# A change to a kernel

A Trainium2 kernel in raw Bass for eight cores. Each change is traced through the code before it is run; then its result is given, and at the end why.

## The inputs

From the reference program:

~~~python
kernel_name = 'mk_conv_seq_d2_conv_nhwc256_r4_4aea4e'
~~~

The reference program's inputs, by name, type and shape, before any split over the cores:

~~~text
x: float32 [32, 56, 56, 64]
L0_conv_kernel: float32 [3, 3, 64]
L1_conv_afno_w1: float32 [2, 16, 4, 32]
L1_conv_afno_b1: float32 [2, 16, 32]
L1_conv_afno_w2: float32 [2, 16, 32, 4]
L1_conv_afno_b2: float32 [2, 16, 4]
L1_conv_wq: float32 [64, 64]
L1_conv_bq: float32 [64]
L1_conv_wk: float32 [64, 64]
L1_conv_bk: float32 [64]
L1_conv_wv: float32 [64, 64]
L1_conv_bv: float32 [64]
L1_conv_lnk_g: float32 [8, 8]
L1_conv_lnk_b: float32 [8, 8]
L1_conv_lnv_g: float32 [8, 8]
L1_conv_lnv_b: float32 [8, 8]
L1_conv_wo: float32 [64, 64]
L1_conv_bo: float32 [64]
L1_conv_w_up: float32 [512, 64]
L1_conv_b_up: float32 [512]
L1_conv_w_down: float32 [64, 512]
L1_conv_b_down: float32 [64]
L1_conv_n1_g: float32 [64]
L1_conv_n1_b: float32 [64]
L1_conv_n2_g: float32 [64]
L1_conv_n2_b: float32 [64]
L1_conv_n3_g: float32 [64]
L1_conv_n3_b: float32 [64]
~~~

## The kernel

This version passes the check below. Parts that the changes do not touch are left out, as marked.

~~~python
from contextlib import ExitStack
import numpy as np
import concourse.bass as bass
import concourse.mybir as mybir
F32 = mybir.dt.float32
I32 = mybir.dt.int32
ALU = mybir.AluOpType
ACT = mybir.ActivationFunctionType
AX_X = mybir.AxisListType.X
B, H, W, C = 32, 56, 56, 64
CORES = 8
BC = B // CORES
PAIRS = BC // 2
TOK = H * W
KW = W // 2 + 1
FREQ = KW * H
NB, EXP, HEADS = 16, 8, 8
BS, DH = C // NB, C // HEADS
# ... lines 19 to 21 left out
EPS, LAM = 1e-5, 0.01
P = 128
BANK = 512
T2 = 2 * W
NT = H // 2
CH = 8 * W
NCH = TOK // CH
QUARTERS = [(0, 7), (7, 7), (14, 7), (21, 8)]
ZT_ORDER = (0, 2, 1, 3, 4, 5, 6, 7)
KW_JOBS = [j for k, n in QUARTERS for j in ((k, 4), (k + 4, n - 4))]
assert sum(n for _, n in QUARTERS) == KW
STEPS = [(n, b) for n in range(len(QUARTERS)) for b in range(2)]
# ... lines 34 to 40 stand in the diff
KV_BANKS = (7, 0, 1, 2, 3, 4, 5)
VT_DVE = (1, 3)
LN1_FROM = NCH - 2
XT_BANK = 0
DOWN_BANKS = {False: (7, 6, 7, 6, 7, 0, 1), True: (7, 6, 7, 6, 7, 6, 7)}
UP_FIRST = [1, 2, 3, 4, 5, 6, 1, 2] + [3, 4, 5, 1, 2, 3, 4, 5]
def whole_chunks(final):
    return range(2, NCH if final else LN1_FROM)
def up_banks(final):
    down, banks = DOWN_BANKS[final], list(UP_FIRST)
    for c in whole_chunks(final):
        banks += [down[c - 1]] + [1 + (6 * (c - 2) + i) % 5 for i in range(6)] + [down[c]]
    return banks if final else banks + [4, 1, 2, 3, 4, 1, 2, 3] + [4, 1, 2, 3, 4, 7, 2, 3]
UP_BANKS = {final: up_banks(final) for final in (False, True)}
# ... lines 55 to 58 left out
NEXT_BANKS = (5, 6)
# ... lines 60 to 64 left out
DW = 2 * ZW
KP = (KW + 1) // 2
HS = 64
TAPS = [(dy, dx) for dy in range(3) for dx in range(3) if (dy, dx) != (1, 1)]
def constants():
# ... lines 70 to 96 left out
    def sum_to_first(n):
        rest, first = np.eye(n), np.zeros((n, n))
# ... lines 99 to 110 left out
def laid_out(w):
# ... lines 112 to 126 left out
    for n in range(NB):
        c, blk = n // 2, n % 2
        rows = slice(n * BS, (n + 1) * BS)
        cols = slice(n * BS - (c // 2) * 16, (n + 1) * BS - (c // 2) * 16)
# ... lines 131 to 174 left out
def build(nc, x, out, groups, places):
    ctx = ExitStack()
    with ctx:
        def sb(name, shape, dt=F32):
            return ctx.enter_context(nc.sbuf_tensor(name, shape, dt))
        stored = ctx.enter_context(nc.semaphore("stored"))
        sems = []
        def sem(name):
            s = ctx.enter_context(nc.semaphore(name))
            sems.append(s)
            return s
        big = sb("big", [P, 2 * 2 * UC * CH])
        used = groups["prep"].shape[1]
        group_sb = {"first": sb("first_w", list(groups["first"].shape)),
                    "second": sb("second_w", list(groups["second"].shape)), "kept": sb("kept_w", list(groups["kept"].shape)),
                    "prep": big[:, 0:used]}
        wt = {n: group_sb[group][0:shape[0], at:at + shape[1]] for n, (group, at, shape) in places.items()}
# ... lines 192 to 194 left out
        l1_w = sb("l1_w", [P, 2 * P])
        up_w = sb("up_w", [P, FF])
        col = {n: wt["w_cols"][:, i:i + 1] for i, n in enumerate(
            ["n1_g", "n1_b", "n2_g", "n2_b", "n3_g", "n3_b", "bq", "bk", "bv", "bo", "lnv_g", "lnv_b", "b_down"])}
        kv_w = sb("kv_w", [P, 2 * P])
        wo_v, wq_g, gc = sb("wo_v", [P, P]), sb("wq_g", [P, P]), sb("gc", [P, P])
        cb0, qb = sb("cb0", [P, 1]), sb("qb", [P, 1])
# ... lines 202 to 208 stand in the diff
        c1 = sb("c1", [P, NT * P])
        flat = sb("flat", [P, H * ZW])
        zw = flat[:, :].rearrange("p (k h r) -> p k h r", h=H, r=2)
        x3 = flat[:, 0:TOK]
        tk = sb("tk", [P, 2 * KP * P])
        tk_tile = tk[:, :].rearrange("p (t c) -> p t c", c=P)
        tk_part = tk[:, :].rearrange("p (k r c) -> p k r c", k=KP, c=P)
        parts = sb("parts", [P, 4 * FREQ])
        f_sb = parts[:, 0:2 * FREQ]
        f_mov = parts[:, 2 * FREQ:4 * FREQ].rearrange("p (b f) -> p b f", f=FREQ)
        ostage = sb("ostage", [P, TOK])
        diag = ostage[:, 0:(len(TAPS) + 1) * 32]
        u_sb = sb("u_sb", [P, U_SLOTS, CH])
        big = big[:, :].rearrange("p (n u t) -> p n u t", n=2, t=CH)
        f_hid = big
# ... lines 224 to 232 left out
        spec = sx[:, :].rearrange("p (b k h) -> p b k h", b=2, h=HS)
        vw = sx[:, 0:2 * FREQ].rearrange("p (h k r) -> p h k r", h=H, r=2)
        sq = sb("sq", [P, 2, BANK])
        over = sq
        ln_sum, ln_std, ln_rstd = (sb("ln_" + n, [P, NT * 2]) for n in ("sum", "std", "rstd"))
        kv_sum, kv_std = (sb("kv_" + n, [P, 2, BANK // DH]) for n in ("sum", "std"))
        tap_p = sb("tap_p", [P, (NCH - NEXT_DVE) * CH])
        kv_rstd = sb("kv_rstd", [P, 4, BANK // DH])
        eps, gelu_ready = sb("eps", [P, 1]), sb("gelu_ready", [P, 1])
        ln_half, ln_prod = sb("ln_half", [P, NT * 2]), sb("ln_prod", [P, NT * 2])
        kv_masked, kvt = sb("kv_masked", [P, P]), sb("kvt", [P, P])
        t1 = sb("t1", [P, P])
        mix = sb("mix", [P, P])
        ps = ctx.enter_context(nc.psum_tensor("ps", [P, 8, BANK], F32))
        first_in, second_in, mid_in, top_in, low_in, prep_in, kept_in = (sem(n) for n in (
            "first_in", "second_in", "mid_in", "top_in", "low_in", "prep_in", "kept_in"))
        diag_out, conv_mm, conv_act, conv_done, eps_set, cols_out = (sem(n) for n in (
            "diag_out", "conv_mm", "conv_act", "conv_done", "eps_set", "cols_out"))
        w_mm, w_act, w_sel, w_fold_mm, fold_out = (sem(n) for n in (
            "w_mm", "w_act", "w_sel", "w_fold_mm", "fold_out"))
        ln1_mm, ln1_sq, ln1_sum, ln1_std, ln1_rstd, x_norm, dw_mm, dw_out, x_kept, w_cols_out = (sem(n) for n in (
            "ln1_mm", "ln1_sq", "ln1_sum", "ln1_std", "ln1_rstd", "x_norm", "dw_mm", "dw_out", "x_kept", "w_cols_out"))
        x_in, next_done, next_tap, next_pool = (sem(n) for n in (
# ... lines 256 to 263 stand in the diff
            "x4_mm", "ln3_sq", "ln3_sum", "ln3_out", "ut_mm", "down_mm", "res_out", "o_out"))
        kv_mm, kc_out, kv_sqd, kv_summed, kv_stdd, kv_rstdd, k_hat, kv_acc = (sem(n) for n in (
            "kv_mm", "kc_out", "kv_sqd", "kv_summed", "kv_stdd", "kv_rstdd", "k_hat", "kv_acc"))
        dc_in, zw_ready, kvt_ready, kv_chain, t1_mm, t1_out, mix_mm, mix_ready = (sem(n) for n in (
            "dc_in", "zw_ready", "kvt_ready", "kv_chain", "t1_mm", "t1_out", "mix_mm", "mix_ready"))
        m_in = [[sem(f"m_in{n}_{b}") for b in range(2)] for n in range(len(QUARTERS))]
        def bank(b, n, parts=P):
            return ps[0:parts, b, 0:n]
        def quarter(n):
            k, m = QUARTERS[n]
            return slice(k * H, (k + m) * H)
        def st_pairs(g):
            return range(2 * g, min(2 * g + 2, KP))
        def moved(b, ri, cols):
            return f_mov[ri:P:2, b, cols], f_sb[b * C:(b + 1) * C, ri * FREQ + cols.start:ri * FREQ + cols.stop]
        def frequencies(g):
            first, n = KW_JOBS[g]
            return (f_sb.rearrange("p (r k h) -> p k r h", r=2, h=H)[:, first:first + n],
# ... lines 282 to 297 left out
        def st_copy(k):
            rows, o = pair_rows(k), (k % 2) * 2 * P
# ... lines 300 to 302 left out
        def wait_shared(eng, even, odd, job):
            if job % 2 == 0:
                eng.wait_ge(even, job // 2 + 1)
            else:
                eng.wait_ge(odd, job // 2 + 1)
        def tap_area(t, row, n):
# ... lines 309 to 311 left out
            rows = xin[:, :].rearrange("p (h w) -> p h w", w=W)
# ... lines 313 to 327 left out
        def conv_tap(dve, conv, i, row, n, done):
            to, before, src = tap_regions(conv, i, row, n)
            dve.scalar_tensor_tensor(to, src, tap_weight(i, row), before, ALU.mult, ALU.add).then_inc(done, 1)
# ... lines 331 to 333 left out
        def deviations(act, first, last, done):
            at = slice(first * 8, last * 8)
            act.activation(ln_std[0:T2, at], ln_sum[0:T2, at], ACT.Sqrt, bias=eps[0:T2, :]).then_inc(done, 1)
# ... lines 337 to 342 left out
        LN1_ORDER, LN1_BANKS = (6, 0, 1, 2, 3, 4, 5), (4, 5, 6, 0, 1, 2, 3)
        PREP_BANK, FOLD_BANK = 7, 4
# ... lines 345 to 347 left out
        def first_sync(sp):
            sp.dma_start(group_sb["first"][:, :], groups["first"]).then_inc(first_in, 16)
# ... lines 350 to 355 left out
        def first_gpsimd(pool):
# ... lines 357 to 359 left out
            pool.memset(spec[:, :, :, H:HS], 0.0)
            pool.wait_ge(second_in, 16)
            pool.tensor_tensor(y_b[:, :], col["b_down"], col["n3_b"], ALU.add)
            pool.tensor_scalar(dc_b[:, :], col["n1_b"], float(np.sqrt(W)), None, ALU.mult)
            pool.tensor_scalar(dc_s[:, :], col["n1_b"], float(np.sqrt(TOK)), None, ALU.mult)
# ... lines 365 to 370 stand in the diff
        def first_tensor(pe):
            def conv_taps(which):
                for t in which:
                    for c in range(4):
                        row = 8 * (PE_BLOCK + c)
# ... lines 376 to 381 left out
                        for r in range(4):
                            lanes = slice(32 * r, 32 * r + 32)
                            to = ps[32 * c:32 * c + 32, r, 0:CH].rearrange("p (h w) -> p h w", w=W)[:, r0:r1, c0:c1]
                            mm = pe.matmul(to, diag[lanes, (t + 1) * 32:(t + 2) * 32], src[lanes],
                                           start=(t < 0), stop=(t == len(TAPS) - 1))
                if t == len(TAPS) - 1:
                    mm.then_inc(conv_mm, 1)
            def centre_tiled():
                pe.wait_ge(prep_in, 16)
                pe.wait_ge(conv_act, 4)
                for s in range(4):
                    for r in range(4):
                        for c in range(4):
                            lanes = slice(32 * c, 32 * c + 32)
                            mm = pe.matmul(ps[0:T2, c, s * P:(s + 1) * P], conv_place(r)[lanes, s * T2:(s + 1) * T2],
                                           wt["k_centre4"][lanes, r * P:(r + 1) * P], start=(r == 0), stop=(r == 3))
                            if s == r == 3:
                                mm.then_inc(ln1_mm, 1)
            def centre(i):
                pe.wait_ge(second_in, 16)
                pe.wait_ge(conv_done, len(TAPS) * (1 if LN1_ORDER[i] == 6 else 2))
                for s in range(4):
                    t = 4 * LN1_ORDER[i] + s
                    mm = pe.matmul(ps[0:T2, LN1_BANKS[i], s * P:(s + 1) * P], x1[:, t * T2:(t + 1) * T2],
                                   wt["k_centre"][:, :], start=True, stop=True)
                mm.then_inc(ln1_mm, 1)
            def rows_dft(i):
                pe.wait_ge(x_norm, i + 1)
                pe.wait_ge(x_kept, i + 1)
                for s in range(4):
                    mm = pe.matmul(ps[:, LN1_BANKS[i], s * DW:(s + 1) * DW], tk_tile[0:T2, 4 * LN1_ORDER[i] + s, :],
                                   wt["k_dft_w"][:, :], start=True, stop=True)
                mm.then_inc(dw_mm, 1)
            def weight_products():
# ... lines 416 to 421 left out
                for u in range(UC):
                    mm = pe.matmul(ps[:, PREP_BANK, 3 * P + 3 + u:3 * P + 4 + u], wt["w_up"][:, u * P:(u + 1) * P],
                                   wt["w_n3_b0"][:, :], start=True, stop=True)
                mm.then_inc(w_mm, 1)
            def folded_weights():
                pe.wait_ge(w_act, 2)
                pe.wait_ge(w_sel, 2)
                pe.wait_ge(dw_out, LN1_BANKS.index(FOLD_BANK) + 1)
# ... lines 430 to 526 left out
        def first_vector(dve):
# ... lines 528 to 539 left out
            def weight_copies():
                biases = wt["w_cols"][:, KV_BIASES:KV_BIASES + 2]
                dve.wait_ge(w_mm, 1)
                dve.tensor_tensor(kvb_col[:, :], ps[:, PREP_BANK, 3 * P:3 * P + 2], biases, ALU.add).then_inc(w_cols_out, 1)
# ... lines 544 to 555 left out
            dve.tensor_tensor(diag[:, 32:].rearrange("p (t c) -> p t c", c=32),
                              wt["k_eye32"].unsqueeze(1).broadcast_to([P, len(TAPS), 32]),
                              wt["w_conv"].unsqueeze(2).broadcast_to([P, len(TAPS), 32]), ALU.mult).then_inc(diag_out, 1)
            dve.wait_ge(low_in, 16)
            for i, (row, n) in enumerate(DVE_ROWS):
                for t in range(len(TAPS)):
# ... lines 562 to 564 left out
                    if t or i:
                        dve.wait_ge(conv_done, i * len(TAPS) + t)
# ... lines 567 to 585 left out
            dve.tensor_copy(wo_v[:, :], ps[:, FOLD_BANK, 3 * P:4 * P])
            dve.scalar_tensor_tensor(wq_g[:, :], wt["k_image_first"][:, :], qb[:, :], ps[:, PREP_BANK, 0:P], ALU.mult, ALU.add)\
               .then_inc(fold_out, 1)
        gk, bk = wt["r_lnk_g"], wt["r_lnk_b"]
        def pair_programs(pair):
# ... lines 591 to 596 stand in the diff
            st_act, st_dve, vt_act, vt_dve, v_dve, v_pool = (sem(f"{n}_{pair}") for n in (
                "st_act", "st_dve", "vt_act", "vt_dve", "v_dve", "v_pool"))
            x4_kept, ln3_guess, ln3_rstd, u_act, u_dve, up_mm, gelu_out = (sem(f"{n}_{pair}") for n in (
                "x4_kept", "ln3_guess", "ln3_rstd", "u_act", "u_dve", "up_mm", "gelu_out"))
            def last_up(held, before):
                return before - banks[:before][::-1].index(held)
            def wait_values(eng, t):
                on_dve = sum(job <= t for job in VALUES_DVE)
                if t in VALUES_DVE:
# ... lines 606 to 614 stand in the diff
                if c in RELU_DVE[step]:
                    eng.wait_ge(relu_dve, on_dve)
                else:
                    eng.wait_ge(relu_act, job + 1 - on_dve)
            def wait_u(eng, c):
                if c < U_ACT:
                    eng.wait_ge(u_act, c + 1)
                else:
                    eng.wait_ge(u_dve, c + 1 - U_ACT)
            def wait_u_slot(eng, c):
                if c >= U_SLOTS:
                    eng.wait_ge(up_mm, 2 * UC * (c - U_SLOTS + 1))
                    eng.wait_ge(res_out, groups_done + c - U_SLOTS + 1)
            def ln1_product(pe, x1_next, g):
                if g == 0:
                    pe.wait_ge(next_done, len(TAPS))
                if g < 2:
                    pe.wait_ge(o_out, groups_done + LN1_FROM - 1)
                if g == NEXT_DVE:
                    pe.wait_ge(next_pool, len(TAPS))
                if g >= 2:
                    pe.wait_ge(next_out, g - 1)
                for s in range(4):
                    t = 4 * g + s
                    mm = pe.matmul(ps[0:T2, NEXT_BANKS[g % 2], s * P:(s + 1) * P], x1_next[:, t * T2:(t + 1) * T2],
                                   wt["k_centre"][:, :], start=True, stop=True)
                mm.then_inc(next_mm, 1)
# ... lines 642 to 656 left out
            DW_BANKS = (2, 3, 4, 7, 5)
            def row_transform(pe, g):
# ... lines 659 to 661 left out
                for s in range(4):
                    mm = pe.matmul(ps[:, DW_BANKS[g % 5], s * DW:(s + 1) * DW], tk_tile[0:T2, 4 * g + s, :],
                                   wt["k_dft_w"][:, :], start=True, stop=True)
                mm.then_inc(next_dw_mm, 1)
# ... lines 666 to 670 left out
            def pair_sync(sp):
                if not final:
                    sp.wait_ge(conv_mm, 1)
                    sp.wait_ge(conv_done, len(DVE_ROWS) * len(TAPS))
                    sp.dma_start(xin[:, :], x[pair + 1, :, :]).then_inc(x_in, 16)
                for n in range(len(QUARTERS)):
                    sp.wait_ge(f_act, n + 1)
                    sp.wait_ge(f_dve, n + 1)
                    for b in range(2):
                        for ri in range(2):
                            sp.dma_start(*moved(b, ri, quarter(n))).then_inc(m_in[n][b], 16)
                for c, n in STORES:
                    at = slice(c * CH, (c + n) * CH)
                    sp.wait_ge(o_out, groups_done + c + n)
                    sp.dma_start(out[pair, :, at], ostage[:, at]).then_inc(stored, 16)
            def pair_tensor(pe):
                pe.wait_ge(spectrum_copied, NT // 4)
                for g in ZT_ORDER:
                    first, n = KW_JOBS[g]
                    if pair > 0 and g == DOWN_BANKS[False][NCH - 1]:
                        pe.wait_ge(o_out, groups_done)
                    if pair == 0 and g == FOLD_BANK:
                        pe.wait_ge(fold_out, 1)
                    for i, k in enumerate(range(first, first + n)):
                        mm = pe.transpose(ps[0:T2, g, i * P:(i + 1) * P], flat[:, k * T2:(k + 1) * T2], eye[:, :])
                    mm.then_inc(zt_mm, 1)
                if pair == 0:
                    pe.wait_ge(kept_in, 16)
                for g, (first, n) in enumerate(KW_JOBS):
                    wait_shared(pe, zt_act, zt_dve, g)
                    for i, k in enumerate(range(first, first + n)):
                        mm = pe.matmul(ps[:, g, i * T2:(i + 1) * T2], tk_tile[0:T2, k, :],
                                       wt["k_dft_h"][:, :], start=True, stop=True)
                    mm.then_inc(dh_mm, 1)
                def layer1(step, sub):
                    n, b = STEPS[step]
                    cols = QUARTERS[n][1] * H
# ... lines 708 to 744 stand in the diff
                            o, at = ((k % 2) * 2 + b) * P, (b * KW + 2 * k) * HS
# ... lines 746 to 762 stand in the diff
                    wait_shared(pe, st_act, st_dve, 2 * part + 1)
                    last = [ks[-1] for _, ks, _ in inverse_banks(part)]
                    for i in range(4):
                        for ri, name in enumerate(("k_idft_re", "k_idft_im")):
                            for odd in range(2):
                                k = 8 * part + 2 * i + odd
                                if k < KW:
                                    rows = slice(odd * HS, odd * HS + H)
                                    mm = pe.matmul(ps[:, ST_BANKS[2 * part + odd], i * T2:(i + 1) * T2],
                                                   tk_part[rows, k // 2, ri, :], wt[name][rows, :],
                                                   start=(ri == 0), stop=(ri == 1))
                                    if ri == 1 and k in last:
                                        mm.then_inc(ih_mm, 1)
                pe.wait_ge(v_out, steps_done + 8)
                def rows_back(g):
                    for s in range(4):
                        t = 4 * g + s
                        mm = pe.matmul(ps[0:DW, g, s * P:(s + 1) * P], sx[:, t * DW:(t + 1) * DW], wt["k_centre"][:, :],
                                       start=True, stop=True)
                    mm.then_inc(vt_mm, 1)
                def image_rows(g):
                    if g in VT_DVE:
                        pe.wait_ge(vt_dve, VT_DVE.index(g) + 1)
# ... lines 786 to 789 left out
                def kv(t):
# ... lines 791 to 794 left out
                    for s in range(2):
                        at = (2 * t + s) * T2
                        mm = pe.matmul(ps[0:T2, held, s * 2 * P:(s + 1) * 2 * P], x3[:, at:at + T2],
                                       kv_w[:, :], start=True, stop=True)
                    mm.then_inc(kv_mm, 1)
# ... lines 800 to 802 left out
                def kv_products(t):
# ... lines 804 to 807 left out
                    for s in range(2):
                        mm = pe.matmul(bank(6, P + 2), vhat[0:T2, t % 3, s, :], khat[0:T2, t % 3, s, :],
                                       start=(t == 0 and s == 0), stop=(t == KV_JOBS - 1 and s == 1))
                    mm.then_inc(kv_acc, 1)
                for t in range(NT // 4 + 5):
# ... lines 813 to 816 left out
                    if t >= 5:
# ... lines 818 to 820 left out
                        for s in range(4):
                            mm = pe.transpose(ps[:, g, s * T2:(s + 1) * T2], tk_tile[0:T2, 4 * g + s, :],
                                              eye[0:T2, 0:T2])
                        mm.then_inc(x3_mm, 1)
# ... lines 825 to 840 left out
                def u_transposes(c):
# ... lines 842 to 844 left out
                    for s in range(4):
                        mm = pe.transpose(ps[:, XT_BANK, s * T2:(s + 1) * T2], tk_tile[0:T2, 4 * c + s, :],
# ... lines 847 to 849 left out
                for g in range(NT // 4):
                    for s in range(4):
                        mm = pe.matmul(ps[0:T2, g, s * P:(s + 1) * P], x3[:, (4 * g + s) * T2:(4 * g + s + 1) * T2], mix[:, :],
# ... lines 853 to 855 left out
                def up(c, jobs):
                    for j in jobs:
# ... lines 858 to 868 left out
                        rows = slice(b * C, (b + 1) * C)
                        pe.matmul(bank(banks[job], CH), up_w[rows, u * P:(u + 1) * P], u_sb[rows, c % U_SLOTS, :],
                                  start=True, stop=True).then_inc(up_mm, 1)
                def down(c, u):
# ... lines 873 to 880 left out
                    for b in range(2):
                        mm = pe.matmul(ps[b * C:(b + 1) * C, down_banks[c], 0:CH],
                                       wt["w_down"][:, u * C:(u + 1) * C], m_hid[:, c % 2, 2 * u + b, :],
                                       start=(u == 0), stop=(u == UC - 1))
                    if u == UC - 1:
                        mm.then_inc(down_mm, 1)
# ... lines 887 to 916 left out
                for u in range(UC if final else UC - 1):
                    down(NCH - 1, u)
                if not final:
# ... lines 920 to 924 left out
            def pair_scalar(act):
                for g in range(0, 8, 2):
                    first, n = KW_JOBS[g]
                    act.wait_ge(zt_mm, steps_done + ZT_ORDER.index(g) + 1)
                    act.activation(tk_tile[0:T2, first:first + n, :],
                                   bank(g, n * P, T2).rearrange("p (k c) -> p k c", c=P), ACT.Copy).then_inc(zt_act, 1)
                for g in range(0, 8, 2):
                    act.wait_ge(dh_mm, steps_done + g + 1)
# ... lines 933 to 966 stand in the diff
                    act.wait_ge(vt_mm, groups_done + g + 1)
                    act.activation(tk[0:DW, g * BANK:(g + 1) * BANK], bank(g, BANK, DW), ACT.Copy).then_inc(vt_act, 1)
                rows_copy(0)
                rows_copy(2)
                def kv_square(t):
# ... lines 972 to 1029 left out
                for c in range(NCH):
# ... lines 1031 to 1034 left out
                    for j in range(2 * UC):
                        job = c * 2 * UC + j
                        act.wait_ge(up_mm, job + 1)
                        act.activation(m_hid[:, c % 2, j, :], bank(banks[job], CH), ACT.Gelu,
                                       bias=up_b[:, j // 2:j // 2 + 1]).then_inc(gelu_out, 1)
# ... lines 1040 to 1042 left out
                if not final:
# ... lines 1044 to 1047 left out
            def pair_vector(dve):
                if pair == 0:
                    dve.wait_ge(cols_out, 1)
                for g in range(1, 8, 2):
                    first, n = KW_JOBS[g]
                    dve.wait_ge(zt_mm, steps_done + ZT_ORDER.index(g) + 1)
                    dve.tensor_copy(tk_tile[0:T2, first:first + n, :],
                                    bank(g, n * P, T2).rearrange("p (k c) -> p k c", c=P)).then_inc(zt_dve, 1)
                dve.wait_ge(dh_mm, steps_done + 1)
                dve.tensor_scalar(ps[:, 0, 0:1], ps[:, 0, 0:1], dc_s[:, :], None, ALU.add).then_inc(dc_in, 1)
                for g in range(1, 8, 2):
                    dve.wait_ge(dh_mm, steps_done + g + 1)
# ... lines 1060 to 1095 stand in the diff
                for part in range(4):
                    for i, (_, ks, held) in enumerate(inverse_banks(part)):
                        at = slice(ks[0], ks[-1] + 1, 2)
                        rows = vw[:, :, at, :].rearrange("p h k r -> p k h r")
                        dve.wait_ge(ih_mm, steps_done + 2 * part + i + 1)
                        dve.tensor_tensor(rows, bank(held, len(ks) * T2).rearrange("p (k h r) -> p k h r", h=H, r=2),
                                          zw[:, at, :, :], ALU.add).then_inc(v_out, 1)
# ... lines 1103 to 1105 left out
                def kv_squares_sum(t):
# ... lines 1107 to 1109 left out
                    dve.tensor_reduce(kv_sum[0:T2, t % 2, :],
                                      kv_sq[0:T2, t % 4, :].rearrange("p (n c) -> p n c", c=DH), AX_X, ALU.add)\
# ... lines 1112 to 1124 left out
                for t in range(NT // 4 + 2):
                    if t < len(VT_DVE):
                        rows_copy(VT_DVE[t])
                    if t < NT // 4:
                        dve.wait_ge(iw_mm, groups_done + t + 1)
                        dve.tensor_tensor(bank(t, BANK, T2), bank(t, BANK, T2), c1[0:T2, t * BANK:(t + 1) * BANK],
                                          ALU.add).then_inc(x2_out, 1)
# ... lines 1132 to 1158 left out
                dve.wait_ge(kv_chain, pair + 1)
                dve.scalar_tensor_tensor(kvt[:, :], bk[:, :], ps[:, 6, P:P + 1], kv_masked[:, :],
                                         ALU.mult, ALU.add).then_inc(kvt_ready, 1)
                dve.wait_ge(t1_mm, pair + 1)
                dve.tensor_copy(t1[:, :], bank(0, P)).then_inc(t1_out, 1)
                dve.wait_ge(mix_mm, pair + 1)
                dve.tensor_tensor(mix[:, :], bank(1, P), gc[:, :], ALU.add).then_inc(mix_ready, 1)
# ... lines 1166 to 1168 left out
                def ln3_inverses(batch):
                    first, last = LN3_BATCHES[batch]
                    at = slice(first * 8, last * 8)
                    half, y, prod = (a[0:T2, at] for a in (ln_half, ln_rstd, ln_prod))
                    guesses = batch * (2 + 3 * NEWTON_STEPS - 1)
                    dve.wait_ge(ln3_sum, groups_done + last)
                    dve.tensor_scalar(half, ln_sum[0:T2, at], EPS, -0.5, ALU.add, ALU.mult).then_inc(ln3_guess, 1)
                    dve.wait_ge(ln3_guess, guesses + 1)
                    dve.tensor_scalar(y.bitcast(I32), half.bitcast(I32), -0.5, float(0x5f3759df - 0x40400000),
                                      ALU.mult, ALU.add).then_inc(ln3_guess, 1)
                    for step in range(NEWTON_STEPS):
                        done = guesses + 2 + 3 * step
                        dve.wait_ge(ln3_guess, done)
                        dve.tensor_tensor(prod, half, y, ALU.mult).then_inc(ln3_guess, 1)
# ... lines 1183 to 1200 left out
                def output(c):
# ... lines 1202 to 1204 left out
                    dve.tensor_tensor(ostage[:, at], bank(down_banks[c], CH), ostage[:, at], ALU.add).then_inc(o_out, 1)
# ... lines 1206 to 1217 left out
                for c in range(NCH):
                    if U_ACT < c + 1 < NCH and (final or c not in whole_chunks(final)):
                        u_copy(c + 1)
                    if not final:
                        for t in range(taps_done, taps_done + NEXT_TAPS[c]):
                            if t == 0:
                                dve.wait_ge(x_in, 16)
# ... lines 1225 to 1227 left out
                            if c in whole_chunks(final) and t == taps_done:
                                u_copy(c + 1)
                        taps_done += NEXT_TAPS[c]
                    if c >= 1 and (final or c < LN1_FROM):
                        output(c - 1)
                    if not final:
# ... lines 1234 to 1238 left out
                if not final:
                    dve.wait_ge(next_std, 1)
                    inverses(dve, 0, NT // 4, next_rstd)
                    dve.wait_ge(next_rstd, 1)
                    for g in range(NT // 4):
# ... lines 1244 to 1254 stand in the diff
                            pool.wait_ge(next_pool, t)
# ... lines 1256 to 1261 stand in the diff
                        .then_inc(ones_out, 1)
                for t in range(KV_JOBS):
                    pool.wait_ge(kv_rstdd, jobs_done + t + 1)
                    pool.wait_ge(kc_out, jobs_done + t + 1)
                    if t >= 3:
# ... lines 1267 to 1272 left out
                def residual(c):
                    if c == 0 and pair > 0:
                        pool.wait_ge(stored, 16 * len(STORES) * pair)
                    wait_u(pool, c)
                    pool.tensor_scalar(ostage[:, c * CH:(c + 1) * CH], u_sb[:, c % U_SLOTS, :], col["n3_g"], y_b[:, :],
                                       ALU.mult, ALU.add).then_inc(res_out, 1)
# ... lines 1279 to 1284 left out
        with nc.Block() as block:
            @block.sync
            def _(sp):
# ... lines 1288 to 1292 left out
            def _(pe):
# ... lines 1294 to 1297 left out
            def _(act):
# ... lines 1299 to 1302 left out
            def _(dve):
# ... lines 1304 to 1307 left out
            def _(pool):
# ... lines 1309 to 1327 left out
~~~

## The check

Each version is built for the chip and then run in the instruction-level simulator with its race detector on. The run must end, and the outputs must be finite and agree with the reference within bounds. A version can fail by a data race, a semaphore race, a deadlock, NaN or inf, wrong values, a read of memory that it has not written, or a refusal by the build. The simulator fills memory that was never written with NaN and refuses most reads of bytes that still belong to an earlier tile.

## Change 1, to the kernel above

~~~diff
--- before.py
+++ after.py
@@ -34,7 +34,13 @@
 HC = 2 * NB * HID // P
 ROW_TILES = P // 32
 CHUNK_OF = [2 * (j % ROW_TILES) + j // ROW_TILES for j in range(HC)]
-ST_BANKS = [(len(STEPS) * HC + g) % 6 for g in range(6)] + [6, 7]
+LAST_STEP = len(STEPS) - 1
+def l1_bank(step, j):
+    return (step + j) % 8
+def l2_bank(step):
+    return l1_bank(step + 1, 0)
+ST_BANKS = [l1_bank(LAST_STEP, j) for j in range(2, HC)] + [l2_bank(LAST_STEP - 1), l2_bank(LAST_STEP)]
+POOL_TAPS_FIRST = 5
 UC = FF // P
 KV_JOBS = NT // 2
 KV_AHEAD, KV_LAG = 6, 6
@@ -202,7 +208,7 @@
         y_b = sb("y_b", [P, 1])
         kvb_col = sb("kvb_col", [P, 2])
         up_b = sb("up_b", [P, UC])
-        shrink_lo, over_b = sb("shrink_lo", [P, 1]), sb("over_b", [P, 1])
+        shrink_lo, over_b, plus_b = (sb(n, [P, 1]) for n in ("shrink_lo", "over_b", "plus_b"))
         dc_b, dc_s = sb("dc_b", [P, 1]), sb("dc_s", [P, 1])
         xin = sb("xin", [P, TOK])
         x1 = sb("x1", [P, TOK])
@@ -256,8 +262,8 @@
             "x_in", "next_done", "next_tap", "next_pool"))
         next_mm, next_out, next_sq, next_sum, next_std, next_rstd, next_norm, next_dw_mm, next_dw_out = (sem(n) for n in (
             "next_mm", "next_out", "next_sq", "next_sum", "next_std", "next_rstd", "next_norm", "next_dw_mm", "next_dw_out"))
-        zt_mm, dh_mm, over_out, spec_out, st_mm, ih_mm, v_out = (sem(n) for n in (
-            "zt_mm", "dh_mm", "over_out", "spec_out", "st_mm", "ih_mm", "v_out"))
+        zt_mm, dh_mm, over_out, below_out, spec_out, spec_last, st_mm, ih_mm, v_out = (sem(n) for n in (
+            "zt_mm", "dh_mm", "over_out", "below_out", "spec_out", "spec_last", "st_mm", "ih_mm", "v_out"))
         vt_mm, iw_mm, x2_out, ln2_sq, ln2_sum, ln2_std, ln2_rstd, ln2_out, x3_mm, x3_out, ones_out = (sem(n) for n in (
             "vt_mm", "iw_mm", "x2_out", "ln2_sq", "ln2_sum", "ln2_std", "ln2_rstd", "ln2_out", "x3_mm", "x3_out", "ones_out"))
         x4_mm, ln3_sq, ln3_sum, ln3_out, ut_mm, down_mm, res_out, o_out = (sem(n) for n in (
@@ -365,6 +371,7 @@
             pool.wait_ge(kept_in, 16)
             pool.tensor_scalar(shrink_lo[:, :], wt["b_l2"][:, :], -1.0, -LAM, ALU.mult, ALU.add)
             pool.tensor_scalar(over_b[:, :], wt["b_l2"][:, :], -LAM, None, ALU.add)
+            pool.tensor_scalar(plus_b[:, :], wt["b_l2"][:, :], LAM, None, ALU.add)
             for n in ("r_lnk_g", "r_lnk_b"):
                 last = pool.tensor_tensor(wt[n][:, :], wt[n][:, :], wt["k_head_mask"][:, :], ALU.mult)
             last.then_inc(cols_out, 1)
@@ -591,6 +598,7 @@
             final = pair == PAIRS - 1
             banks, down_banks = UP_BANKS[final], DOWN_BANKS[final]
             groups_done, jobs_done, steps_done = pair * (NT // 4), pair * KV_JOBS, pair * len(STEPS)
+            shrunk = pair * LAST_STEP
             spectrum_copied = next_dw_out if pair else dw_out
             zt_act, zt_dve, f_act, f_dve, relu_act, relu_dve, l1_mm, l2_mm = (sem(f"{n}_{pair}") for n in (
                 "zt_act", "zt_dve", "f_act", "f_dve", "relu_act", "relu_dve", "l1_mm", "l2_mm"))
@@ -606,9 +614,9 @@
                     eng.wait_ge(v_dve, on_dve)
                 else:
                     eng.wait_ge(v_pool, t + 1 - on_dve)
-            def wait_hid_slot(eng, step, half):
+            def wait_hid_slot(eng, step):
                 if step >= 2:
-                    eng.wait_ge(l2_mm, 2 * (step - 2) + half + 1)
+                    eng.wait_ge(l2_mm, step - 1)
             def wait_relu(eng, job):
                 step, c = divmod(job, HC)
                 on_dve = sum(len(chunks) for chunks in RELU_DVE[:step]) + sum(d <= c for d in RELU_DVE[step])
@@ -708,37 +716,40 @@
                     if sub == 0:
                         pe.wait_ge(m_in[n][b], 32 * (pair + 1))
                     for g in range(ROW_TILES):
-                        job = step * HC + sub * ROW_TILES + g
-                        if job < 6:
-                            wait_shared(pe, f_act, f_dve, job)
+                        j = sub * ROW_TILES + g
+                        if step == 0:
+                            wait_shared(pe, f_act, f_dve, j)
+                        elif j < HC - 1:
+                            wait_relu(pe, (step - 1) * HC + j + 1)
+                        elif step == 1:
+                            wait_relu(pe, 0)
                         else:
-                            wait_relu(pe, job - 6)
+                            pe.wait_ge(below_out, shrunk + step - 1)
                         rows = slice(32 * g, 32 * g + 32)
-                        pe.matmul(bank(job % 6, cols), l1_w[rows, sub * P:(sub + 1) * P], f_mov[rows, b, quarter(n)],
+                        pe.matmul(bank(l1_bank(step, j), cols), l1_w[rows, sub * P:(sub + 1) * P], f_mov[rows, b, quarter(n)],
                                   start=True, stop=True).then_inc(l1_mm, 1)
                 def layer2(step, half):
                     cols = QUARTERS[STEPS[step][0]][1] * H
-                    if half == 0 and step < 2:
-                        wait_shared(pe, f_act, f_dve, 6 + step)
-                    elif half == 0:
-                        pe.wait_ge(spec_out, steps_done + step - 1)
+                    if half == 0 and step < LAST_STEP:
+                        wait_relu(pe, (step + 1) * HC)
                     for last in (2, 3):
                         wait_relu(pe, step * HC + half * ROW_TILES + last)
                     for q in range(ROW_TILES):
                         j = half * ROW_TILES + q
                         c = CHUNK_OF[j]
-                        mm = pe.matmul(ps[32 * q:32 * q + 32, 6 + step % 2, 0:cols],
+                        mm = pe.matmul(ps[32 * q:32 * q + 32, l2_bank(step), 0:cols],
                                        wt["w_l2"][:, c * 32:(c + 1) * 32], f_hid[:, step % 2, j, 0:cols],
                                        start=(half == 0), stop=(half == 1))
-                    mm.then_inc(l2_mm, 1)
+                    if half == 1:
+                        mm.then_inc(l2_mm, 1)
                 def spectrum_transposes(g):
                     if g < 6:
-                        job = len(STEPS) * HC - 6 + g
-                        wait_relu(pe, job)
-                        last = min(max(2 * k + 1 for k in st_pairs(g)), KW - 1)
-                        pe.wait_ge(spec_out, steps_done + max(i + 1 for i, (n, _) in enumerate(STEPS) if QUARTERS[n][0] <= last))
-                    else:
-                        pe.wait_ge(spec_out, steps_done + len(STEPS))
+                        wait_relu(pe, LAST_STEP * HC + 2 + g)
+                    last = min(max(2 * k + 1 for k in st_pairs(g)), KW - 1)
+                    steps = max(i + 1 for i, (n, _) in enumerate(STEPS) if QUARTERS[n][0] <= last)
+                    pe.wait_ge(spec_out, shrunk + min(steps, LAST_STEP))
+                    if steps > LAST_STEP:
+                        pe.wait_ge(spec_last, pair + 1)
                     for k in st_pairs(g):
                         n = pair_rows(k)
                         for b in range(2):
@@ -746,17 +757,14 @@
                             mm = pe.transpose(ps[0:n, ST_BANKS[g], o:o + P], sx[:, at:at + n], eye[:, :])
                     mm.then_inc(st_mm, 1)
                 for step in range(len(STEPS)):
-                    layer1(step, 0)
+                    for sub in range(2):
+                        layer1(step, sub)
                     if step >= 1:
-                        layer2(step - 1, 1)
-                    layer1(step, 1)
-                    if step == len(STEPS) - 1:
-                        for g in range(2):
-                            spectrum_transposes(g)
-                    layer2(step, 0)
-                spectrum_transposes(2)
-                layer2(len(STEPS) - 1, 1)
-                for g in range(3, 8):
+                        for half in range(2):
+                            layer2(step - 1, half)
+                for half in range(2):
+                    layer2(LAST_STEP, half)
+                for g in range(8):
                     spectrum_transposes(g)
                 for part in range(4):
                     wait_shared(pe, st_act, st_dve, 2 * part)
@@ -933,34 +941,38 @@
                     if g == 0:
                         act.wait_ge(dc_in, pair + 1)
                     act.activation(*frequencies(g), ACT.Copy).then_inc(f_act, 1)
-                def hidden(step, half):
+                def hidden(step):
                     cols = QUARTERS[STEPS[step][0]][1] * H
-                    wait_hid_slot(act, step, half)
-                    for c in range(half * ROW_TILES, (half + 1) * ROW_TILES):
+                    wait_hid_slot(act, step)
+                    for c in range(HC):
                         if c not in RELU_DVE[step]:
                             job = step * HC + c
                             act.wait_ge(l1_mm, job + 1)
-                            act.activation(f_hid[:, step % 2, c, 0:cols], bank(job % 6, cols), ACT.Relu,
+                            act.activation(f_hid[:, step % 2, c, 0:cols], bank(l1_bank(step, c), cols), ACT.Relu,
                                            bias=wt["b_l1"][:, CHUNK_OF[c]:CHUNK_OF[c] + 1]).then_inc(relu_act, 1)
                 def above(step):
-                    cols = QUARTERS[STEPS[step][0]][1] * H
-                    act.wait_ge(l2_mm, 2 * step + 2)
-                    if step >= 2:
-                        act.wait_ge(spec_out, steps_done + step - 1)
-                    act.activation(over[:, step % 2, 0:cols], bank(6 + step % 2, cols), ACT.Relu,
-                                   bias=over_b[:, :]).then_inc(over_out, 1)
+                    n, b = STEPS[step]
+                    first, count = QUARTERS[n]
+                    act.wait_ge(l2_mm, step + 1)
+                    if step < LAST_STEP:
+                        act.activation(spec[:, b, first:first + count, 0:H],
+                                       bank(l2_bank(step), count * H).rearrange("p (k h) -> p k h", h=H),
+                                       ACT.Identity, bias=plus_b[:, :]).then_inc(below_out, 1)
+                    else:
+                        act.wait_ge(spec_out, shrunk + step - 1)
+                        act.activation(over[:, step % 2, 0:count * H], bank(l2_bank(step), count * H), ACT.Relu,
+                                       bias=over_b[:, :]).then_inc(over_out, 1)
                 def spectrum_copies(g):
                     act.wait_ge(st_mm, steps_done + g + 1)
                     for k in st_pairs(g):
                         cp = act.activation(*st_copy(k), ACT.Copy)
                     cp.then_inc(st_act, 1)
                 for step in range(len(STEPS)):
-                    hidden(step, 0)
+                    hidden(step)
                     if step >= 1:
                         above(step - 1)
-                    hidden(step, 1)
+                above(LAST_STEP)
                 spectrum_copies(0)
-                above(len(STEPS) - 1)
                 for g in range(2, 8, 2):
                     spectrum_copies(g)
                 def rows_copy(g):
@@ -1060,36 +1072,43 @@
                     dve.tensor_copy(*frequencies(g)).then_inc(f_dve, 1)
                 dve.wait_ge(zt_mm, steps_done + 1)
                 dve.tensor_scalar(zw[:, 0, :, 0], zw[:, 0, :, 0], dc_b[:, :], None, ALU.add).then_inc(zw_ready, 1)
-                def hidden(step, half):
+                def hidden(step):
                     cols = QUARTERS[STEPS[step][0]][1] * H
-                    wait_hid_slot(dve, step, half)
-                    for c in range(half * ROW_TILES, (half + 1) * ROW_TILES):
+                    wait_hid_slot(dve, step)
+                    for c in range(HC):
                         if c in RELU_DVE[step]:
                             job = step * HC + c
                             dve.wait_ge(l1_mm, job + 1)
-                            dve.tensor_scalar(f_hid[:, step % 2, c, 0:cols], bank(job % 6, cols),
+                            dve.tensor_scalar(f_hid[:, step % 2, c, 0:cols], bank(l1_bank(step, c), cols),
                                               wt["b_l1"][:, CHUNK_OF[c]:CHUNK_OF[c] + 1], 0.0, ALU.add, ALU.max)\
                                .then_inc(relu_dve, 1)
-                def shrink(step):
+                def band(step):
                     n, b = STEPS[step]
                     first, count = QUARTERS[n]
+                    dve.wait_ge(below_out, shrunk + step + 1)
+                    if step >= 2:
+                        dve.wait_ge(spec_out, shrunk + step - 1)
+                    dve.tensor_scalar(over[:, step % 2, 0:count * H].rearrange("p (k h) -> p k h", h=H),
+                                      spec[:, b, first:first + count, 0:H], 0.0, 2 * LAM, ALU.max, ALU.min).then_inc(over_out, 1)
+                def shrink_last():
+                    n, b = STEPS[LAST_STEP]
+                    first, count = QUARTERS[n]
                     src, above = (a.rearrange("p (k h) -> p k h", h=H) for a in (
-                        bank(6 + step % 2, count * H), over[:, step % 2, 0:count * H]))
-                    dve.wait_ge(over_out, steps_done + step + 1)
+                        bank(l2_bank(LAST_STEP), count * H), over[:, LAST_STEP % 2, 0:count * H]))
+                    dve.wait_ge(over_out, steps_done + LAST_STEP + 1)
                     dve.scalar_tensor_tensor(spec[:, b, first:first + count, 0:H], src, shrink_lo[:, :], above,
-                                             ALU.subtract, ALU.min).then_inc(spec_out, 1)
+                                             ALU.subtract, ALU.min).then_inc(spec_last, 1)
                 def spectrum_copies(g):
                     dve.wait_ge(st_mm, steps_done + g + 1)
                     for k in st_pairs(g):
                         cp = dve.tensor_copy(*st_copy(k))
                     cp.then_inc(st_dve, 1)
                 for step in range(len(STEPS)):
-                    hidden(step, 0)
-                    hidden(step, 1)
+                    hidden(step)
                     if step >= 1:
-                        shrink(step - 1)
+                        band(step - 1)
+                shrink_last()
                 spectrum_copies(1)
-                shrink(len(STEPS) - 1)
                 for g in range(3, 8, 2):
                     spectrum_copies(g)
                 dve.wait_ge(zw_ready, pair + 1)
@@ -1244,11 +1263,9 @@
                         ln1_norm(dve, g)
                 output(NCH - 1)
             def pair_gpsimd(pool):
-                if not final:
+                def next_taps(taps):
                     rows = (8 * NEXT_DVE, H - 8 * NEXT_DVE)
-                    pool.wait_ge(x_in, 16)
-                    pool.wait_ge(ln1_mm, LN1_BANKS.index(0))
-                    for t in range(len(TAPS)):
+                    for t in taps:
                         to, before, src = tap_regions(x1, t, *rows)
                         product = tap_product(t, *rows, tap_p[:, :])
                         if t:
@@ -1256,6 +1273,19 @@
                         pool.tensor_scalar(product, src, tap_weight(t, rows[0]), None, ALU.mult).then_inc(next_tap, 1)
                         pool.wait_ge(next_tap, t + 1)
                         pool.tensor_tensor(to, before, product, ALU.add).then_inc(next_pool, 1)
+                if not final:
+                    pool.wait_ge(x_in, 16)
+                    pool.wait_ge(ln1_mm, LN1_BANKS.index(0))
+                    next_taps(range(POOL_TAPS_FIRST))
+                for step in range(LAST_STEP):
+                    n, b = STEPS[step]
+                    first, count = QUARTERS[n]
+                    part = spec[:, b, first:first + count, 0:H]
+                    pool.wait_ge(over_out, steps_done + step + 1)
+                    pool.tensor_tensor(part, part, over[:, step % 2, 0:count * H].rearrange("p (k h) -> p k h", h=H), ALU.subtract)\
+                        .then_inc(spec_out, 1)
+                if not final:
+                    next_taps(range(POOL_TAPS_FIRST, len(TAPS)))
                 for t in range(NT // 4):
                     pool.wait_ge(iw_mm, groups_done + t + 1)
                     pool.memset(tk[0:T2, t * BANK:(t + 1) * BANK].rearrange("p (n c) -> p n c", c=C)[:, :, 0:1], 1.0)\
~~~

### Trace

1. Hunks in order.
 - Constants: `l1_bank`, `l2_bank`, a new `ST_BANKS`, `POOL_TAPS_FIRST = 5`.
 - New `plus_b` [P,1], written on GpSimd.
 - New semaphores `below_out` and `spec_last`; new offset `shrunk = pair * LAST_STEP`.
 - `wait_hid_slot` now waits on `l2_mm` once per step.
 - PE: layer1 rotates over 8 banks, layer2 moves to `l2_bank`, the transposes get new waits, and the loop order changes.
 - ACT: `above` writes `spec` through Identity, except at the last step, where it writes `over`.
 - DVE: `band` and `shrink_last` replace `shrink`.
 - GpSimd: the taps are split, with 7 subtractions on `spec` between them.

2. Sizes. `KW` = 29 and the quarters are 7, 7, 7, 8. `STEPS` has 8 entries and `LAST_STEP` = 7. `CHUNK_OF` with `ROW_TILES` 4 and layer2's two halves fit `HC` = 8. `ST_BANKS` = (7+2..7+7)%8 = 1,2,3,4,5,6, then `l2_bank(6)` = 7 and `l2_bank(7)` = 0. All eight are distinct.

3. Arithmetic. With v = p + b_l2, ACT writes v+λ. `band` writes clamp(v+λ, 0, 2λ), and GpSimd subtracts it. For v>λ the result is v−λ, in the middle 0, and below −λ it is v+λ. This is the soft shrink. `shrink_last` computes min(v+λ, relu(v−λ)), the same function. Values close.

4. Layer1 banks. Step 0, j: bank j, after `wait_shared(pe, f_act, f_dve, j)`, whose copy read that bank. Step 1, j=0: bank 1, last read by relu job 1, and the wait is `wait_relu(pe, 0*8+0+1)`. Step 1, j=7: bank 0, wait `wait_relu(pe, 0)`. Step 4, j=7: bank 3 = `l2_bank(2)`; the wait is `below_out >= shrunk+3`, and `above(2)` makes the third increment. Step 7, j=7: bank 6 = `l2_bank(5)`, wait 6, made by `above(5)`. Row tiles g=0..3 go to four different banks, so the row-tile collision in the Trainium skill's PSUM page does not arise within a group.

5. Layer2 banks. Step 0 writes bank 1 = `l1_bank(1,0)` after `wait_relu(pe, 8)`. Step 6 writes bank 7 after job 56. Step 7 writes bank 0 = `l1_bank(7,1)`, read by relu job 57. The waits for c = 2 and 3 cover it if those two chunks are on different engines. `RELU_DVE` is left out, but the same pair of waits has to cover chunks 0 to 3 of `f_hid`, so job 57 is covered wherever those operands are. Half 0 starts and half 1 accumulates back to back, with the four q in separate quadrants.

6. Hidden slots. `hidden(s)` waits `l2_mm >= s-1`, and layer2(s−2) is increment s−1. For s=2 this is 1; for s=7 it is 6. The semaphore is per pair. This closes.

7. Deadlock? ACT runs hidden(0), hidden(1), above(0), hidden(2), above(1), and so on. Layer1(2), j=7 needs above(0), which needs layer2(0), issued before layer1(2). Layer2(1) needs relu job 16, which follows above(0). `band(2)` needs `spec_out` 1, and GpSimd makes it from `band(0)`. GpSimd first waits `x_in`, whose load waits only on `conv_mm` and `conv_done` from the first phase. No cycle.

8. `plus_b` reaching ACT. It is written before `last.then_inc(cols_out, 1)`. DVE waits `cols_out` in pair 0 and then increments `dc_in`, which ACT awaits at `frequencies(0)`. It follows the same path as `over_b`.

9. Transposes. g=0: pairs 0 and 1, last = 3, quarter 0, `spec_out` 2. g=6: last = 27, 8 steps, so `spec_out` 7 and `spec_last`. Bank 7 was read by above(6) before that, and bank 0 by `shrink_last`. These close. Across pairs, `spec_out` counts 7 per pair and `spec_last` 1, matching `shrunk` and `pair + 1`.

10. `over_out` has two incrementing engines. DVE: `ALU.max, ALU.min).then_inc(over_out, 1)` in band(0..6), 7 per pair. ACT: `bias=over_b[:, :]).then_inc(over_out, 1)` at the last step, 1 per pair. The total is 8, consistent with `steps_done`. Can the ACT increment arrive before the seventh from DVE?
 ACT's last `above` waits `l2_mm >= 8` and `spec_out >= shrunk + 6`. Value 6 is GpSimd's subtraction for step 5, which waited `over_out >= steps_done + 6`, so band(0..5) are ordered before it. Band(6) is not.

11. Is band(6) ordered by the other wait? `l2_mm` 8 comes from layer2(7), which needs DVE's relus of step 7. The DVE program is `hidden(7)` and then `band(6)`, so those relus precede band(6) and do not imply it. ACT's own above(6) lets band(6) start (`below_out >= shrunk+7`) but does not await it. Nothing else lies between above(6) and above(7) on ACT. No edge from band(6) to ACT's increment exists.

12. Consequence. GpSimd at step=6 executes `pool.wait_ge(over_out, steps_done + 7)`. After six band increments, the value 7 can come either from band(6) or from ACT's last `above`. In the second case GpSimd reads `over[:, 0]` while band(6) is still writing it. The likely timing hides this, since layer2(7)'s eight matmuls separate above(6) from above(7), but that is duration and not order. The final wait at `steps_done + 8` needs both increments and is sound.

13. The `over` slots. ACT writes slot 1 at step 7, last read by subtraction 5, which is covered by `spec_out` 6. Slot 0 for band(6) needs subtraction 4, `shrunk + 5`, as written. That choice of wait suits the slot and leaves the count uncovered. `spec_out` itself is raised only by GpSimd, and `below_out` only by ACT, so neither mixes.

14. Remaining: the taps. t=0..4 run, then 5..7 after the subtractions. t=5 waits for `next_pool` 5, which the first part reached. PE waits for the full count `len(TAPS)`. This closes. The GpSimd operands are SBUF only, so its lack of PSUM access is respected.

15. Weighing. Banks, slots, arithmetic and progress hold. The one fault is `over_out`, raised by DVE and ACT with no order between its seventh and eighth increments while GpSimd waits for seven. A detector that follows ordering, not timing, should report that the wait can be met by different increments. The overlap on `over` slot 0 is its consequence and ranks second. The forecast is a semaphore race in the first pair.

Verdict before the run: it fails with a semaphore race (chance of passing: 12 in 100).

### Result

The version failed with a semaphore race.

~~~text
SemaphoreRace: Activation (I-2514) increments semaphore 144:over_out from 7 to 8 and is not ordered after Pool (I-4359)'s wait for it >= 7, which can be met by DVE (I-3495) (incremented it to 7) and also by this update: on hardware the wait may pass after either.
~~~

## Trying a fix

Steps 10 to 12 found this: Activation's 7 to 8 is `above(7)`, DVE's increment to 7 is `band(6)`, and Pool waits for 7 on `over_out`. The repair must order the eighth increment after the seventh; a wait in `above` suffices and leaves every count unchanged.

~~~diff
--- before.py
+++ after.py
@@ -961,4 +961,5 @@
                     else:
                         act.wait_ge(spec_out, shrunk + step - 1)
+                        act.wait_ge(over_out, steps_done + step)
                         act.activation(over[:, step % 2, 0:count * H], bank(l2_bank(step), count * H), ACT.Relu,
                                        bias=over_b[:, :]).then_inc(over_out, 1)
~~~

The new wait asks for 7 in the first pair, so Activation's increment to 8 follows the seventh that Pool counts. The increment is then safe for that wait. `band(6)` needs `above(6)`, already issued, and subtraction 4, so no cycle appears. The next pair's ninth increment follows `shrink_last`, which waits for 8. What remains is a fault in another hunk that the first report hid, perhaps in left-out code that shares `sq` or `sx`. Chance of passing: 86 in 100.

The patched version passed the check.

The pass confirms that ordering ACT's increment after `band(6)` removes the reported race; no hunk was tested alone, and the patched version was not run on a chip. The patch cures the fault. It gives up the freedom of the last `above` to overlap `band(6)`, whose `over` slots differ. The try says that the repair must order the eighth increment after the seventh, which is stricter than the rule: an order after GpSimd's wait for seven would also do. A semaphore of its own for ACT's increment, awaited in `shrink_last`, would keep that freedom; `over_out` would then gain 7 per pair, so GpSimd's waits would have to count from `shrunk`.

## Why change 1 failed

A count names a particular update only while every other increment that could reach it is ordered after the wait or after the increments that the wait counts. This is the semaphore rule for a wait for at least a count, and the message applies it. Before the change, only ACT's `above` raised `over_out`, so program order on one engine gave each count its meaning. If ACT came first on a chip, GpSimd could subtract from `spec` what `over` slot 0 held before `band(6)` had finished, giving wrong values. The code settles that possibility; how likely the timing is was not run.

The trace in hindsight. Steps 10 and 11 decided it. Step 12 has one false remark: "layer2(7)'s eight matmuls separate above(6) from above(7)". `layer2(7)` waits for no `below_out`, so its matmuls follow `layer2(6)` and may run during `above(6)`; the margin is smaller than stated. Step 5 leaned on `RELU_DVE`, which is left out. The pass of the patched version supports the closings on banks, slots and progress under the simulator.

To carry over. When a change makes a second engine increment an existing semaphore, check each wait on it: a second engine's increment that the wait does not count, and by which it could also be met in place of a counted one, must be ordered after that wait or after the increments that the wait counts. Proof of six earlier increments does not cover the seventh.
